# A change to a kernel

A Trainium2 kernel in raw Bass. Each change is traced through the code before it is run; then its result is given, and at the end why.

## The inputs

The reference program's inputs, by name, type and shape:

~~~text
r_dense_features: float32 [512, 128]
ids: int32 [512, 26]
tbl_0: float32 [125000, 128]
tbl_1: float32 [1250, 128]
tbl_2: float32 [1250, 128]
tbl_3: float32 [12500, 128]
tbl_4: float32 [1250, 128]
tbl_5: float32 [12500, 128]
tbl_6: float32 [12500, 128]
tbl_7: float32 [1000, 128]
tbl_8: float32 [1250, 128]
tbl_9: float32 [1250, 128]
tbl_10: float32 [12500, 128]
tbl_11: float32 [1250, 128]
tbl_12: float32 [12500, 128]
tbl_13: float32 [12500, 128]
tbl_14: float32 [1000, 128]
tbl_15: float32 [12500, 128]
tbl_16: float32 [1250, 128]
tbl_17: float32 [1000, 128]
tbl_18: float32 [1250, 128]
tbl_19: float32 [1000, 128]
tbl_20: float32 [1000, 128]
tbl_21: float32 [12500, 128]
tbl_22: float32 [1000, 128]
tbl_23: float32 [1000, 128]
tbl_24: float32 [1000, 128]
tbl_25: float32 [1000, 128]
W_top1: float32 [607, 512]
b_top1: float32 [512]
W_top2: float32 [512, 256]
b_top2: float32 [256]
W_top3: float32 [256, 1]
~~~

## The kernel

This version passes the check below.

~~~python
import concourse.bass as bass
from concourse import mybir
from contextlib import ExitStack
BATCH = 512
D = 128
P = 128
ROWS = [125000, 1250, 1250, 12500, 1250, 12500, 12500, 1000, 1250, 1250, 12500, 1250, 12500,
        12500, 1000, 12500, 1250, 1000, 1250, 1000, 1000, 12500, 1000, 1000, 1000, 1000]
NUM_SPARSE = len(ROWS)
F = NUM_SPARSE + 1
H1, H2 = 512, 256
NT = BATCH // P
ONE_HOT = [7, 14, 17, 19, 20, 22, 23]
GATHERED = [i for i in range(NUM_SPARSE) if i not in ONE_HOT]
ORDER = [0] + [i + 1 for i in ONE_HOT + GATHERED]
G0 = 1 + len(ONE_HOT)
KR = 125
CHUNKS = [ROWS[i] // KR for i in ONE_HOT]
MAXC = max(CHUNKS)
KINDS = sorted(set(CHUNKS))
GROUPS = [GATHERED[i:i + 4] for i in range(0, len(GATHERED), 4)]
NG = len(GATHERED)
AFTER_QUARTER = [[0], [1], [2], range(3, len(GROUPS))]
SPLIT_AFTER = [[0, 1], [2], [3], [4], [5], [6], [7], []]
Q = 32
SLOTS = 7
NQ = 4
QS = P // NQ
PAIR = 2 * P
PARTS = SLOTS + 1
TABLE_RING = 3
SPLIT_RING = 3
OH_RING = 4
def pair_rows():
    row = D
    for a in range(F):
        for b in range(a + 1, F):
            f, g = sorted((ORDER.index(a), ORDER.index(b)))
            yield Q * ((g - 1) // SLOTS) + f, (g - 1) % SLOTS, row
            row += 1
def dlrm_tower(nc, dense_t, idx_dram, oh_ids, tables, w1_dram, wb_dram, b1_dram, w2_dram, b2_dram, w3_dram, out):
    fp32 = mybir.dt.float32
    f32r = mybir.dt.float32r
    i32 = mybir.dt.int32
    ALU = mybir.AluOpType
    ACT = mybir.ActivationFunctionType
    ctx = ExitStack()
    with ctx:
        def sb(name, shape, dt=fp32):
            return ctx.enter_context(nc.sbuf_tensor(name, shape, dt))
        def sem(name):
            return ctx.enter_context(nc.semaphore(name))
        idx = sb("idx", [P, NT, NUM_SPARSE], i32)
        rows = sb("rows", [P, 2, NG, D])
        space = sb("space", [P, PARTS * H1])
        table = space[:, 0:TABLE_RING * MAXC * D].rearrange("p (r n) -> p r n", r=TABLE_RING)
        w1 = space[:, :].rearrange("p (c n) -> p c n", c=PARTS)
        table_hi = sb("table_hi", [P, SPLIT_RING, MAXC * D], f32r)
        table_lo = sb("table_lo", [P, SPLIT_RING, MAXC * D], f32r)
        ids_all = sb("ids_all", [P, TABLE_RING, BATCH], i32)
        ids_f = sb("ids_f", [P, 2, BATCH])
        square = sb("square", [P, BATCH])
        one = sb("one", [P, 1])
        one_hot = sb("one_hot", [P, OH_RING, BATCH], f32r)
        row_no_i = sb("row_no_i", [P, len(KINDS), MAXC], i32)
        minus_row_no = sb("minus_row_no", [P, len(KINDS)])
        row_no = sb("row_no", [P, len(KINDS), MAXC])
        ident = sb("ident", [P, P])
        e_t = sb("e_t", [D, BATCH, Q])
        dense = sb("dense", [D, BATCH])
        dense_hi = sb("dense_hi", [D, BATCH], f32r)
        dense_lo = sb("dense_lo", [D, BATCH], f32r)
        z = sb("z", [P, SLOTS, P])
        z_hi = sb("z_hi", [P, SLOTS, PAIR], f32r)
        z_lo = sb("z_lo", [P, SLOTS, PAIR], f32r)
        w1_hi = sb("w1_hi", [P, PARTS, H1], f32r)
        w1_lo = sb("w1_lo", [P, PARTS, H1], f32r)
        w2 = sb("w2", [P, H1 // P, H2])
        w3 = sb("w3", [P, H2 // P])
        b1 = sb("b1", [P, H1 // P])
        b2 = sb("b2", [P, H2 // P])
        h1 = sb("h1", [P, H1 // P, PAIR])
        h2 = square[:, :].rearrange("p (m b) -> p m b", m=H2 // P)
        y = ids_f[0:1, 0, :]
        ps = ctx.enter_context(nc.psum_tensor("ps", [P, 8 * 512], fp32))
        bank = ps[:, :].rearrange("p (k n) -> p k n", k=8)
        gram = ps[:, :].rearrange("p (k t n) -> p k t n", k=4, n=P)
        l1_bank = [4, 5, 0, 1]
        idx_in = sem("idx_in")
        dense_in = sem("dense_in")
        ids_in = [sem(f"ids_in{i}") for i in range(TABLE_RING)]
        table_in = [[sem(f"table_in{i}_{h}") for h in range(2)] for i in range(TABLE_RING)]
        w_in = sem("w_in")
        w1_in = sem("w1_in")
        rows_in = [[sem(f"rows_in{t}_{q}") for q in range(len(GROUPS))] for t in range(NT)]
        cleared = sem("cleared")
        ident_ready = sem("ident_ready")
        iota_ready = sem("iota_ready")
        row_no_ready = sem("row_no_ready")
        pad_ready = sem("pad_ready")
        z_cleared = sem("z_cleared")
        dense_ready = sem("dense_ready")
        dense_hi_ready = sem("dense_hi_ready")
        dense_lo_ready = sem("dense_lo_ready")
        w1_summed = sem("w1_summed")
        w1_hi_ready = sem("w1_hi_ready")
        w1_lo_ready = sem("w1_lo_ready")
        hi_ready = sem("hi_ready")
        lo_ready = sem("lo_ready")
        ids_f_ready = sem("ids_f_ready")
        squared = sem("squared")
        one_hot_dve = sem("one_hot_dve")
        one_hot_act = sem("one_hot_act")
        one_hot_used = sem("one_hot_used")
        transposed = sem("transposed")
        table_kept = sem("table_kept")
        kept_act = sem("kept_act")
        kept_dve = sem("kept_dve")
        gram_done = sem("gram_done")
        z_act = sem("z_act")
        z_dve = sem("z_dve")
        z_hi_ready = sem("z_hi_ready")
        z_lo_ready = sem("z_lo_ready")
        h1_done = sem("h1_done")
        h1_act = sem("h1_act")
        h1_dve = sem("h1_dve")
        h2_done = sem("h2_done")
        h2_act = sem("h2_act")
        h2_dve = sem("h2_dve")
        y_done = sem("y_done")
        y_kept = sem("y_kept")
        stored = sem("stored")
        def half_cols(k, h):
            middle = CHUNKS[k] // 2 * D
            return slice(0, middle) if h == 0 else slice(middle, CHUNKS[k] * D)
        def wait_groups(eng, n):
            eng.wait_ge(kept_act, (n + 1) // 2)
            if n >= 2:
                eng.wait_ge(kept_dve, n // 2)
        def group_places(t, q):
            f = G0 + 4 * q
            return e_t[:, t * P:(t + 1) * P, f:f + len(GROUPS[q])].rearrange("p b f -> p f b")
        def group_bank(t, q):
            n = (t * len(GROUPS) + q) % 2
            return bank[:, 6 + n, 0:P * len(GROUPS[q])].rearrange("p (f b) -> p f b", b=P)
        def take_interactions(copy, t, q, quadrants):
            two_banks = gram[:, (t % 2 * NQ + q) % 3, :, :]
            for s in quadrants:
                b0 = QS * q + s
                for j in range(4):
                    n = min(SLOTS, F - 1 - SLOTS * j)
                    g0 = F * s + 1 + SLOTS * j
                    last = copy(z[Q * j:Q * (j + 1), 0:n, b0:b0 + QS - 3:4].rearrange("p c t -> p t c"),
                                two_banks[Q * s:Q * (s + 1), :, g0:g0 + n])
            return last
        def z_cols(t, q):
            b0 = QS * q
            return slice(b0, b0 + QS), slice(t % 2 * P + b0, t % 2 * P + b0 + QS)
        block = ctx.enter_context(nc.Block())
        @block.sync
        def _(sp):
            sp.dma_start(idx[:], idx_dram).then_inc(idx_in, 16)
            for k, f in enumerate(ONE_HOT):
                slot = k % TABLE_RING
                src = tables[f].rearrange("(p c) d -> p (c d)", p=KR)
                if k >= TABLE_RING:
                    sp.wait_ge(ids_f_ready, k - TABLE_RING + 1)
                sp.dma_start(ids_all[:, slot, :], oh_ids[k:k + 1, :].partition_broadcast(P)).then_inc(ids_in[slot], 16)
                if k >= TABLE_RING:
                    sp.wait_ge(hi_ready, 2 * (k - TABLE_RING + 1))
                    sp.wait_ge(lo_ready, 2 * (k - TABLE_RING + 1))
                for h in range(2):
                    cols = half_cols(k, h)
                    sp.dma_start(table[0:112, slot, cols], src[0:112, cols]).then_inc(table_in[slot][h], 16)
                    sp.dma_start(table[112:KR, slot, cols], src[112:KR, cols]).then_inc(table_in[slot][h], 16)
                if k == 0:
                    sp.dma_start(dense[:], dense_t).then_inc(dense_in, 16)
            sp.dma_start(w2[:], w2_dram).then_inc(w_in, 16)
            sp.dma_start(w3[:], w3_dram).then_inc(w_in, 16)
            sp.dma_start(b1[:], b1_dram).then_inc(w_in, 16)
            sp.dma_start(b2[:], b2_dram).then_inc(w_in, 16)
            sp.wait_ge(hi_ready, 2 * len(ONE_HOT))
            sp.wait_ge(lo_ready, 2 * len(ONE_HOT))
            sp.dma_start(space[:], w1_dram).then_inc(w1_in, 16)
            sp.dma_start(h1[:, 0:2, :].rearrange("p n b -> p (n b)"), wb_dram).then_inc(w1_in, 16)
            sp.wait_ge(y_kept, NT // 2)
            sp.dma_start(out, y).then_inc(stored, 16)
            sp.wait_ge(stored, 16)
        @block.gpsimd
        def _(pool):
            for i, c in enumerate(KINDS):
                nc.gpsimd.iota(row_no_i[:, i, 0:c], pattern=[[1, c]], base=0, channel_multiplier=c
                               ).then_inc(iota_ready, 1)
            nc.gpsimd.memset(ident[:], 0.0).then_inc(cleared, 1)
            pool.wait_ge(cleared, 1)
            nc.gpsimd.affine_select(out=ident[:], in_=ident[:], compare_op=ALU.not_equal, fill=1.0, base=0,
                                    pattern=[[-1, P]], channel_multiplier=1).then_inc(ident_ready, 1)
            pool.wait_ge(idx_in, 16)
            for t in range(NT):
                for n, f in enumerate(GATHERED):
                    if t >= 2 and n % 4 == 0:
                        pool.wait_ge(transposed, (t - 2) * len(GROUPS) + n // 4 + 1)
                    nc.gpsimd.indirect_dma_start(
                        out=rows[:, t % 2, n, :], out_offset=None, in_=tables[f],
                        in_offset=bass.IndirectOffsetOnAxis(ap=idx[:, t, f:f + 1], axis=0),
                    ).then_inc(rows_in[t][n // 4], 16)
        @block.vector
        def _(dve):
            nc.vector.memset(e_t[:, :, F:Q], 0.0).then_inc(pad_ready, 1)
            nc.vector.memset(z[3 * Q:P, F - 1 - 3 * SLOTS:SLOTS, :], 0.0).then_inc(z_cleared, 1)
            dve.wait_ge(iota_ready, len(KINDS))
            for i, c in enumerate(KINDS):
                nc.vector.tensor_copy(row_no[:, i, 0:c], row_no_i[:, i, 0:c]).then_inc(row_no_ready, 1)
                nc.vector.tensor_scalar(minus_row_no[:, i:i + 1], row_no_i[:, i, c - 1:c], -1.0, None, ALU.mult
                                        ).then_inc(row_no_ready, 1)
            nc.vector.memset(one[:], 1.0).then_inc(row_no_ready, 1)
            dve.wait_ge(row_no_ready, 2 * len(KINDS) + 1)
            for k in range(len(ONE_HOT)):
                kind = KINDS.index(CHUNKS[k])
                for c in range(CHUNKS[k] - 1):
                    if c in (0, CHUNKS[k] // 2):
                        h = int(c > 0)
                        cols = half_cols(k, h)
                        dve.wait_ge(hi_ready, 2 * k + h + 1)
                        if k >= SPLIT_RING:
                            dve.wait_ge(one_hot_used, sum(CHUNKS[:k - SPLIT_RING + 1]))
                        nc.vector.tensor_tensor(table_lo[0:KR, k % SPLIT_RING, cols],
                                                table[0:KR, k % TABLE_RING, cols],
                                                table_hi[0:KR, k % SPLIT_RING, cols].bitcast(fp32), ALU.subtract
                                                ).then_inc(lo_ready, 1)
                        if c == 0:
                            dve.wait_ge(ids_f_ready, k + 1)
                    n = sum(CHUNKS[:k]) + c
                    if n >= OH_RING:
                        dve.wait_ge(one_hot_used, n - OH_RING + 1)
                    nc.vector.tensor_scalar(one_hot[0:KR, n % OH_RING, :], ids_f[0:KR, k % 2, :],
                                            row_no[0:KR, kind, c:c + 1], None, ALU.is_equal
                                            ).then_inc(one_hot_dve, 1)
            dve.wait_ge(dense_hi_ready, 1)
            nc.vector.tensor_tensor(dense_lo[:], dense[:], dense_hi[:].bitcast(fp32), ALU.subtract
                                    ).then_inc(dense_lo_ready, 1)
            def keep_groups(t, qs):
                for q in qs:
                    n = t * len(GROUPS) + q
                    if n % 2:
                        dve.wait_ge(transposed, n + 1)
                        nc.vector.tensor_copy(group_places(t, q), group_bank(t, q)).then_inc(kept_dve, 1)
            def z_rest(i):
                cols, pair_cols = z_cols(i // NQ, i % NQ)
                dve.wait_ge(z_hi_ready, i + 1)
                nc.vector.tensor_tensor(z_lo[:, :, pair_cols], z[:, :, cols], z_hi[:, :, pair_cols].bitcast(fp32),
                                        ALU.subtract).then_inc(z_lo_ready, 1)
            keep_groups(0, range(len(GROUPS)))
            dve.wait_ge(w1_in, 32)
            nc.vector.tensor_tensor(w1[:, SLOTS, :], w1[:, SLOTS, :], h1[:, 0:2, :].rearrange("p n b -> p (n b)"),
                                    ALU.add).then_inc(w1_summed, 1)
            for t in range(NT):
                for q in range(NQ):
                    i = NQ * t + q
                    dve.wait_ge(gram_done, i + 1)
                    if i >= NQ:
                        dve.wait_ge(z_hi_ready, i - NQ + 1)
                        dve.wait_ge(z_lo_ready, i - NQ + 1)
                    take_interactions(nc.vector.tensor_copy, t, q, (0, 1)).then_inc(z_dve, 1)
                    if t < NT - 1:
                        keep_groups(t + 1, AFTER_QUARTER[q])
                    if q or t % 2:
                        z_rest(i - 1)
                    if q == NQ - 1 and t % 2:
                        z_rest(i)
                    for c in SPLIT_AFTER[i] if t < 2 else ():
                        dve.wait_ge(w1_hi_ready, c + 1)
                        nc.vector.tensor_tensor(w1_lo[:, c, :], w1[:, c, :], w1_hi[:, c, :].bitcast(fp32),
                                                ALU.subtract).then_inc(w1_lo_ready, 1)
                if t % 2 == 0:
                    continue
                u = t // 2
                if u == 0:
                    dve.wait_ge(w_in, 16 * 4)
                for n in (1, 3):
                    dve.wait_ge(h1_done, 4 * u + n + 1)
                    nc.vector.tensor_scalar(h1[:, n, :], bank[:, l1_bank[n], 0:PAIR], b1[:, n:n + 1], 0.0,
                                            ALU.add, ALU.max).then_inc(h1_dve, 1)
                dve.wait_ge(h2_done, 2 * u + 2)
                nc.vector.tensor_scalar(h2[:, 1, :], bank[:, 3, 0:PAIR], b2[:, 1:2], 0.0, ALU.add, ALU.max
                                        ).then_inc(h2_dve, 1)
        @block.scalar
        def _(act):
            def keep_table(k):
                act.wait_ge(one_hot_used, sum(CHUNKS[:k + 1]))
                nc.scalar.copy(e_t[:, :, 1 + k], bank[:, 6 + k % 2, :]).then_inc(table_kept, 1)
            def split(k):
                slot = k % TABLE_RING
                act.wait_ge(ids_in[slot], 16 * (k // TABLE_RING + 1))
                if k >= 2:
                    act.wait_ge(one_hot_dve, sum(c - 1 for c in CHUNKS[:k - 1]))
                    act.wait_ge(one_hot_act, k - 1)
                nc.scalar.copy(ids_f[:, k % 2, :], ids_all[:, slot, :]).then_inc(ids_f_ready, 1)
                for h in range(2):
                    cols = half_cols(k, h)
                    act.wait_ge(table_in[slot][h], 32 * (k // TABLE_RING + 1))
                    if k >= SPLIT_RING:
                        act.wait_ge(one_hot_used, sum(CHUNKS[:k - SPLIT_RING + 1]))
                    nc.scalar.copy(table_hi[0:KR, k % SPLIT_RING, cols], table[0:KR, slot, cols]).then_inc(hi_ready, 1)
            split(0)
            for k in range(len(ONE_HOT)):
                if k + 1 < len(ONE_HOT):
                    split(k + 1)
                if k == 0:
                    act.wait_ge(dense_in, 16)
                    nc.scalar.copy(e_t[:, :, 0], dense[:]).then_inc(dense_ready, 1)
                    nc.scalar.copy(dense_hi[:], dense[:]).then_inc(dense_hi_ready, 1)
                    act.wait_ge(row_no_ready, 2 * len(KINDS) + 1)
                kind = KINDS.index(CHUNKS[k])
                n = sum(CHUNKS[:k + 1]) - 1
                act.wait_ge(ids_f_ready, k + 1)
                if k:
                    act.wait_ge(one_hot_act, k)
                nc.scalar.activation(square[0:KR, :], ids_f[0:KR, k % 2, :], ACT.Square,
                                     bias=minus_row_no[0:KR, kind:kind + 1]).then_inc(squared, 1)
                act.wait_ge(squared, k + 1)
                if n >= OH_RING:
                    act.wait_ge(one_hot_used, n - OH_RING + 1)
                nc.scalar.activation(one_hot[0:KR, n % OH_RING, :], square[0:KR, :], ACT.Relu,
                                     bias=one[0:KR, :], scale=-2.0).then_inc(one_hot_act, 1)
                if k >= 1:
                    keep_table(k - 1)
            keep_table(len(ONE_HOT) - 1)
            def keep_groups(t, qs):
                for q in qs:
                    n = t * len(GROUPS) + q
                    if n % 2 == 0:
                        act.wait_ge(transposed, n + 1)
                        nc.scalar.copy(group_places(t, q), group_bank(t, q)).then_inc(kept_act, 1)
            keep_groups(0, range(len(GROUPS)))
            act.wait_ge(w1_in, 32)
            act.wait_ge(w1_summed, 1)
            for t in range(NT):
                for q in range(NQ):
                    i = NQ * t + q
                    act.wait_ge(gram_done, i + 1)
                    if i >= NQ:
                        act.wait_ge(z_hi_ready, i - NQ + 1)
                        act.wait_ge(z_lo_ready, i - NQ + 1)
                    take_interactions(nc.scalar.copy, t, q, (2, 3)).then_inc(z_act, 1)
                    if t < NT - 1:
                        keep_groups(t + 1, AFTER_QUARTER[q])
                    cols, pair_cols = z_cols(t, q)
                    act.wait_ge(z_act, i + 1)
                    act.wait_ge(z_dve, i + 1)
                    if i == 0:
                        act.wait_ge(z_cleared, 1)
                    nc.scalar.copy(z_hi[:, :, pair_cols], z[:, :, cols]).then_inc(z_hi_ready, 1)
                    for c in SPLIT_AFTER[i] if t < 2 else ():
                        nc.scalar.copy(w1_hi[:, c, :], w1[:, c, :]).then_inc(w1_hi_ready, 1)
                if t % 2 == 0:
                    continue
                u = t // 2
                if u == 0:
                    act.wait_ge(w_in, 16 * 4)
                for n in (0, 2):
                    act.wait_ge(h1_done, 4 * u + n + 1)
                    nc.scalar.activation(h1[:, n, :], bank[:, l1_bank[n], 0:PAIR], ACT.Relu, bias=b1[:, n:n + 1]
                                         ).then_inc(h1_act, 1)
                act.wait_ge(h2_done, 2 * u + 1)
                nc.scalar.activation(h2[:, 0, :], bank[:, 2, 0:PAIR], ACT.Relu, bias=b2[:, 0:1]).then_inc(h2_act, 1)
                act.wait_ge(y_done, u + 1)
                nc.scalar.copy(y[:, u * PAIR:(u + 1) * PAIR], bank[0:1, 2, PAIR:2 * PAIR]).then_inc(y_kept, 1)
        @block.tensor
        def _(pe):
            n = 0
            for k in range(len(ONE_HOT)):
                if k >= 2:
                    pe.wait_ge(table_kept, k - 1)
                for c in range(CHUNKS[k]):
                    if c in (0, CHUNKS[k] // 2):
                        pe.wait_ge(hi_ready, 2 * k + int(c > 0) + 1)
                        pe.wait_ge(lo_ready, 2 * k + int(c > 0) + 1)
                    if c < CHUNKS[k] - 1:
                        pe.wait_ge(one_hot_dve, n - k + 1)
                    else:
                        pe.wait_ge(one_hot_act, k + 1)
                    rows_c = slice(c * D, (c + 1) * D)
                    nc.tensor.matmul(bank[:, 6 + k % 2, :], table_hi[0:KR, k % SPLIT_RING, rows_c],
                                     one_hot[0:KR, n % OH_RING, :], start=c == 0, stop=False)
                    nc.tensor.matmul(bank[:, 6 + k % 2, :], table_lo[0:KR, k % SPLIT_RING, rows_c],
                                     one_hot[0:KR, n % OH_RING, :], start=False, stop=c == CHUNKS[k] - 1
                                     ).then_inc(one_hot_used, 1)
                    n += 1
            pe.wait_ge(ident_ready, 1)
            pe.wait_ge(table_kept, len(ONE_HOT))
            def transpose_groups(t, qs):
                for q in qs:
                    n = t * len(GROUPS) + q
                    pe.wait_ge(rows_in[t][q], 16 * len(GROUPS[q]))
                    if n >= 2:
                        wait_groups(pe, n - 1)
                    for i in range(len(GROUPS[q])):
                        last = nc.tensor.transpose(group_bank(t, q)[:, i, :], rows[:, t % 2, 4 * q + i, :], ident[:])
                    last.then_inc(transposed, 1)
            transpose_groups(0, range(len(GROUPS)))
            for t in range(NT):
                u = t // 2
                wait_groups(pe, (t + 1) * len(GROUPS))
                if t == 0:
                    pe.wait_ge(pad_ready, 1)
                    pe.wait_ge(dense_ready, 1)
                for q in range(NQ):
                    i = t % 2 * NQ + q
                    if i >= 3:
                        pe.wait_ge(z_act, NQ * t + q - 2)
                        pe.wait_ge(z_dve, NQ * t + q - 2)
                    elif i == 1 and u:
                        pe.wait_ge(y_kept, u)
                    for g in range(QS // 4):
                        b0 = t * P + q * QS + 4 * g
                        last = nc.tensor.matmul(gram[:, i % 3, g, 0:4 * F],
                                                e_t[:, b0:b0 + 4, :].rearrange("p s f -> p (s f)"),
                                                e_t[:, b0:b0 + 4, 0:F], start=True, stop=True)
                    last.then_inc(gram_done, 1)
                    if t < NT - 1:
                        transpose_groups(t + 1, AFTER_QUARTER[q])
                if t % 2 == 0:
                    continue
                cols = slice(u * PAIR, (u + 1) * PAIR)
                def layer1(n, weights, part, x, start=False, stop=False):
                    return nc.tensor.matmul(bank[:, l1_bank[n], 0:PAIR], weights[:, part, n * P:(n + 1) * P], x,
                                            start=start, stop=stop)
                if u == 0:
                    pe.wait_ge(dense_lo_ready, 1)
                    pe.wait_ge(w1_hi_ready, PARTS)
                    pe.wait_ge(w1_lo_ready, PARTS)
                pe.wait_ge(z_act, NQ * t + 3)
                pe.wait_ge(z_dve, NQ * t + 3)
                for n in range(H1 // P):
                    layer1(n, w1_hi, SLOTS, dense_hi[:, cols], start=True)
                    layer1(n, w1_hi, SLOTS, dense_lo[:, cols])
                    layer1(n, w1_lo, SLOTS, dense_hi[:, cols])
                pe.wait_ge(z_hi_ready, NQ * (t + 1))
                for n in range(H1 // P):
                    for c in range(SLOTS):
                        layer1(n, w1_hi, c, z_hi[:, c, :])
                        layer1(n, w1_lo, c, z_hi[:, c, :])
                    if n == 0:
                        pe.wait_ge(z_lo_ready, NQ * (t + 1))
                    for c in range(SLOTS):
                        last = layer1(n, w1_hi, c, z_lo[:, c, :], stop=c == SLOTS - 1)
                    last.then_inc(h1_done, 1)
                for m in range(H2 // P):
                    for n in range(H1 // P):
                        if m == 0:
                            if n % 2 == 0:
                                pe.wait_ge(h1_act, 2 * u + n // 2 + 1)
                            else:
                                pe.wait_ge(h1_dve, 2 * u + n // 2 + 1)
                        last = nc.tensor.matmul(bank[:, 2 + m, 0:PAIR], w2[:, n, m * P:(m + 1) * P], h1[:, n, :],
                                                start=n == 0, stop=n == H1 // P - 1)
                    last.then_inc(h2_done, 1)
                y_row = bank[0:1, 2, PAIR:2 * PAIR]
                pe.wait_ge(h2_act, u + 1)
                nc.tensor.matmul(y_row, w3[:, 0:1], h2[:, 0, :], start=True, stop=False)
                pe.wait_ge(h2_dve, u + 1)
                nc.tensor.matmul(y_row, w3[:, 1:2], h2[:, 1, :], start=False, stop=True).then_inc(y_done, 1)
def kernel(**inputs):
    import numpy as np
    import concourse.bacc as bacc
    from concourse.bass_utils import run_bass_kernel_spmd
    ids = np.asarray(inputs["ids"])
    w1 = np.asarray(inputs["W_top1"])
    pairs = D + F * (F - 1) // 2
    w1_laid = np.zeros((P, PARTS, H1), w1.dtype)
    for p, c, row in pair_rows():
        w1_laid[p, c] = w1[row]
    w1_laid[:, SLOTS] = w1[0:D]
    laid_out = {
        "dense_t": np.asarray(inputs["r_dense_features"]).T,
        "idx": ids.reshape(NT, P, NUM_SPARSE).transpose(1, 0, 2),
        "oh_ids": ids.T[ONE_HOT],
        "w1": w1_laid.reshape(P, PARTS * H1),
        "wb": w1[pairs:pairs + D],
        "b1": np.asarray(inputs["b_top1"]).reshape(H1 // P, P).T,
        "w2": np.asarray(inputs["W_top2"]).reshape(H1 // P, P, H2).transpose(1, 0, 2),
        "b2": np.asarray(inputs["b_top2"]).reshape(H2 // P, P).T,
        "w3": np.asarray(inputs["W_top3"]).reshape(H2 // P, P).T,
    }
    laid_out.update({f"tbl_{i}": inputs[f"tbl_{i}"] for i in range(NUM_SPARSE)})
    nc = bacc.Bacc("TRN2", target_bir_lowering=False, num_devices=1)
    arrays, dram = {}, {}
    for name, a in laid_out.items():
        a = np.ascontiguousarray(a)
        arrays[f"in_{name}"] = a
        dram[name] = nc.dram_tensor(f"in_{name}", a.shape, mybir.dt.from_np(a.dtype), kind="ExternalInput").ap()
    out = nc.dram_tensor("out_y", (1, BATCH), mybir.dt.float32, kind="ExternalOutput").ap()
    dlrm_tower(nc, dram["dense_t"], dram["idx"], dram["oh_ids"], [dram[f"tbl_{i}"] for i in range(NUM_SPARSE)],
               dram["w1"], dram["wb"], dram["b1"], dram["w2"], dram["b2"], dram["w3"], out)
    result = run_bass_kernel_spmd(nc, [arrays], core_ids=[0])
    return result.results[0]["out_y"].reshape(BATCH, 1)
~~~

## The check

Each version is built for the chip and then run in the instruction-level simulator with its race detector on. The run must end, and the outputs must be finite and agree with the reference within bounds. A version can fail by a data race, a semaphore race, a deadlock, NaN or inf, wrong values, a read of memory that it has not written, or a refusal by the build. The simulator fills memory that was never written with NaN and refuses most reads of bytes that still belong to an earlier tile.

## Change 1, to the kernel above

~~~diff
--- before.py
+++ after.py
@@ -10,33 +10,41 @@
 F = NUM_SPARSE + 1
 H1, H2 = 512, 256
 NT = BATCH // P
-ONE_HOT = [7, 14, 17, 19, 20, 22, 23]
+ONE_HOT = [7, 14, 17, 19, 20, 22, 23, 24]
 GATHERED = [i for i in range(NUM_SPARSE) if i not in ONE_HOT]
 ORDER = [0] + [i + 1 for i in ONE_HOT + GATHERED]
 G0 = 1 + len(ONE_HOT)
 KR = 125
-CHUNKS = [ROWS[i] // KR for i in ONE_HOT]
-MAXC = max(CHUNKS)
-KINDS = sorted(set(CHUNKS))
+C = ROWS[ONE_HOT[0]] // KR
 GROUPS = [GATHERED[i:i + 4] for i in range(0, len(GATHERED), 4)]
 NG = len(GATHERED)
-AFTER_QUARTER = [[0], [1], [2], range(3, len(GROUPS))]
-SPLIT_AFTER = [[0, 1], [2], [3], [4], [5], [6], [7], []]
+AFTER_QUARTER = [[[0, 1], [2], [3, 4], []], [[0], [1], [2], [3, 4]]]
+SPLIT_AFTER = [[0], [1], [2], [3], [4], [5], [6], []]
 Q = 32
-SLOTS = 7
+SLOTS = 6
+FOLDED = F - 1 - P // Q * SLOTS
+G1 = 1 + FOLDED
 NQ = 4
 QS = P // NQ
 PAIR = 2 * P
 PARTS = SLOTS + 1
 TABLE_RING = 3
 SPLIT_RING = 3
-OH_RING = 4
+OH_RING = 6
+ACT_CHUNKS = [[C - 1] if k % 2 == 0 else [3, C - 1] for k in range(len(ONE_HOT))]
+def made_by_act(k, c):
+    return sum(map(len, ACT_CHUNKS[:k])) + len([i for i in ACT_CHUNKS[k] if i < c])
+def made_by_dve(k, c):
+    return C * k + c - made_by_act(k, c)
 def pair_rows():
     row = D
     for a in range(F):
         for b in range(a + 1, F):
             f, g = sorted((ORDER.index(a), ORDER.index(b)))
-            yield Q * ((g - 1) // SLOTS) + f, (g - 1) % SLOTS, row
+            if g < G1:
+                yield F + f, g - 1, row
+            else:
+                yield Q * ((g - G1) // SLOTS) + f, (g - G1) % SLOTS, row
             row += 1
 def dlrm_tower(nc, dense_t, idx_dram, oh_ids, tables, w1_dram, wb_dram, b1_dram, w2_dram, b2_dram, w3_dram, out):
     fp32 = mybir.dt.float32
@@ -53,18 +61,17 @@
         idx = sb("idx", [P, NT, NUM_SPARSE], i32)
         rows = sb("rows", [P, 2, NG, D])
         space = sb("space", [P, PARTS * H1])
-        table = space[:, 0:TABLE_RING * MAXC * D].rearrange("p (r n) -> p r n", r=TABLE_RING)
+        table = space[:, 0:TABLE_RING * C * D].rearrange("p (r n) -> p r n", r=TABLE_RING)
         w1 = space[:, :].rearrange("p (c n) -> p c n", c=PARTS)
-        table_hi = sb("table_hi", [P, SPLIT_RING, MAXC * D], f32r)
-        table_lo = sb("table_lo", [P, SPLIT_RING, MAXC * D], f32r)
+        table_hi = sb("table_hi", [P, SPLIT_RING, C * D], f32r)
+        table_lo = sb("table_lo", [P, SPLIT_RING, C * D], f32r)
         ids_all = sb("ids_all", [P, TABLE_RING, BATCH], i32)
-        ids_f = sb("ids_f", [P, 2, BATCH])
         square = sb("square", [P, BATCH])
         one = sb("one", [P, 1])
         one_hot = sb("one_hot", [P, OH_RING, BATCH], f32r)
-        row_no_i = sb("row_no_i", [P, len(KINDS), MAXC], i32)
-        minus_row_no = sb("minus_row_no", [P, len(KINDS)])
-        row_no = sb("row_no", [P, len(KINDS), MAXC])
+        row_no_i = sb("row_no_i", [P, C], i32)
+        row_no = sb("row_no", [P, C])
+        minus_row_no = sb("minus_row_no", [P, C])
         ident = sb("ident", [P, P])
         e_t = sb("e_t", [D, BATCH, Q])
         dense = sb("dense", [D, BATCH])
@@ -81,7 +88,7 @@
         b2 = sb("b2", [P, H2 // P])
         h1 = sb("h1", [P, H1 // P, PAIR])
         h2 = square[:, :].rearrange("p (m b) -> p m b", m=H2 // P)
-        y = ids_f[0:1, 0, :]
+        y = sb("y", [1, BATCH])
         ps = ctx.enter_context(nc.psum_tensor("ps", [P, 8 * 512], fp32))
         bank = ps[:, :].rearrange("p (k n) -> p k n", k=8)
         gram = ps[:, :].rearrange("p (k t n) -> p k t n", k=4, n=P)
@@ -98,7 +105,9 @@
         iota_ready = sem("iota_ready")
         row_no_ready = sem("row_no_ready")
         pad_ready = sem("pad_ready")
-        z_cleared = sem("z_cleared")
+        copies_ready = sem("copies_ready")
+        folded_act = sem("folded_act")
+        folded_dve = sem("folded_dve")
         dense_ready = sem("dense_ready")
         dense_hi_ready = sem("dense_hi_ready")
         dense_lo_ready = sem("dense_lo_ready")
@@ -107,7 +116,6 @@
         w1_lo_ready = sem("w1_lo_ready")
         hi_ready = sem("hi_ready")
         lo_ready = sem("lo_ready")
-        ids_f_ready = sem("ids_f_ready")
         squared = sem("squared")
         one_hot_dve = sem("one_hot_dve")
         one_hot_act = sem("one_hot_act")
@@ -130,9 +138,8 @@
         y_done = sem("y_done")
         y_kept = sem("y_kept")
         stored = sem("stored")
-        def half_cols(k, h):
-            middle = CHUNKS[k] // 2 * D
-            return slice(0, middle) if h == 0 else slice(middle, CHUNKS[k] * D)
+        def half_cols(h):
+            return slice(h * C // 2 * D, (h + 1) * C // 2 * D)
         def wait_groups(eng, n):
             eng.wait_ge(kept_act, (n + 1) // 2)
             if n >= 2:
@@ -143,15 +150,21 @@
         def group_bank(t, q):
             n = (t * len(GROUPS) + q) % 2
             return bank[:, 6 + n, 0:P * len(GROUPS[q])].rearrange("p (f b) -> p f b", b=P)
-        def take_interactions(copy, t, q, quadrants):
-            two_banks = gram[:, (t % 2 * NQ + q) % 3, :, :]
+        def take_interactions(copy, eng, folded, t, q, quadrants):
+            i = NQ * t + q
+            two_banks = gram[:, i % (2 * NQ) % 3, :, :]
+            def take(s, j, rows, g0, n):
+                b0 = QS * q + s
+                return copy(z[Q * j:Q * j + rows, 0:n, b0:b0 + QS - 3:4].rearrange("p c t -> p t c"),
+                            two_banks[Q * s:Q * s + rows, :, F * s + g0:F * s + g0 + n])
             for s in quadrants:
-                b0 = QS * q + s
-                for j in range(4):
-                    n = min(SLOTS, F - 1 - SLOTS * j)
-                    g0 = F * s + 1 + SLOTS * j
-                    last = copy(z[Q * j:Q * (j + 1), 0:n, b0:b0 + QS - 3:4].rearrange("p c t -> p t c"),
-                                two_banks[Q * s:Q * (s + 1), :, g0:g0 + n])
+                take(s, 0, Q, 1, FOLDED).then_inc(folded, 1)
+            for s in quadrants:
+                for j in range(1, 4):
+                    take(s, j, Q, G1 + SLOTS * j, SLOTS)
+            eng.wait_ge(folded, len(quadrants) * (i + 1))
+            for s in quadrants:
+                last = take(s, 0, F, G1, SLOTS)
             return last
         def z_cols(t, q):
             b0 = QS * q
@@ -164,13 +177,14 @@
                 slot = k % TABLE_RING
                 src = tables[f].rearrange("(p c) d -> p (c d)", p=KR)
                 if k >= TABLE_RING:
-                    sp.wait_ge(ids_f_ready, k - TABLE_RING + 1)
+                    sp.wait_ge(one_hot_dve, made_by_dve(k - TABLE_RING + 1, 0))
+                    sp.wait_ge(one_hot_act, made_by_act(k - TABLE_RING + 1, 0))
                 sp.dma_start(ids_all[:, slot, :], oh_ids[k:k + 1, :].partition_broadcast(P)).then_inc(ids_in[slot], 16)
                 if k >= TABLE_RING:
                     sp.wait_ge(hi_ready, 2 * (k - TABLE_RING + 1))
                     sp.wait_ge(lo_ready, 2 * (k - TABLE_RING + 1))
                 for h in range(2):
-                    cols = half_cols(k, h)
+                    cols = half_cols(h)
                     sp.dma_start(table[0:112, slot, cols], src[0:112, cols]).then_inc(table_in[slot][h], 16)
                     sp.dma_start(table[112:KR, slot, cols], src[112:KR, cols]).then_inc(table_in[slot][h], 16)
                 if k == 0:
@@ -184,13 +198,11 @@
             sp.dma_start(space[:], w1_dram).then_inc(w1_in, 16)
             sp.dma_start(h1[:, 0:2, :].rearrange("p n b -> p (n b)"), wb_dram).then_inc(w1_in, 16)
             sp.wait_ge(y_kept, NT // 2)
-            sp.dma_start(out, y).then_inc(stored, 16)
+            sp.dma_start(out, y[:]).then_inc(stored, 16)
             sp.wait_ge(stored, 16)
         @block.gpsimd
         def _(pool):
-            for i, c in enumerate(KINDS):
-                nc.gpsimd.iota(row_no_i[:, i, 0:c], pattern=[[1, c]], base=0, channel_multiplier=c
-                               ).then_inc(iota_ready, 1)
+            nc.gpsimd.iota(row_no_i[:], pattern=[[1, C]], base=0, channel_multiplier=C).then_inc(iota_ready, 1)
             nc.gpsimd.memset(ident[:], 0.0).then_inc(cleared, 1)
             pool.wait_ge(cleared, 1)
             nc.gpsimd.affine_select(out=ident[:], in_=ident[:], compare_op=ALU.not_equal, fill=1.0, base=0,
@@ -206,36 +218,37 @@
                     ).then_inc(rows_in[t][n // 4], 16)
         @block.vector
         def _(dve):
-            nc.vector.memset(e_t[:, :, F:Q], 0.0).then_inc(pad_ready, 1)
-            nc.vector.memset(z[3 * Q:P, F - 1 - 3 * SLOTS:SLOTS, :], 0.0).then_inc(z_cleared, 1)
-            dve.wait_ge(iota_ready, len(KINDS))
-            for i, c in enumerate(KINDS):
-                nc.vector.tensor_copy(row_no[:, i, 0:c], row_no_i[:, i, 0:c]).then_inc(row_no_ready, 1)
-                nc.vector.tensor_scalar(minus_row_no[:, i:i + 1], row_no_i[:, i, c - 1:c], -1.0, None, ALU.mult
-                                        ).then_inc(row_no_ready, 1)
+            nc.vector.memset(e_t[:, :, F + FOLDED:Q], 0.0).then_inc(pad_ready, 1)
+            dve.wait_ge(iota_ready, 1)
+            nc.vector.tensor_copy(row_no[:], row_no_i[:]).then_inc(row_no_ready, 1)
+            nc.vector.tensor_scalar(minus_row_no[:], row_no_i[:], -1.0, None, ALU.mult).then_inc(row_no_ready, 1)
             nc.vector.memset(one[:], 1.0).then_inc(row_no_ready, 1)
-            dve.wait_ge(row_no_ready, 2 * len(KINDS) + 1)
+            dve.wait_ge(row_no_ready, 3)
+            def table_rest(k, h):
+                cols = half_cols(h)
+                dve.wait_ge(hi_ready, 2 * k + h + 1)
+                if k >= SPLIT_RING:
+                    dve.wait_ge(one_hot_used, C * (k - SPLIT_RING + 1))
+                nc.vector.tensor_tensor(table_lo[0:KR, k % SPLIT_RING, cols], table[0:KR, k % TABLE_RING, cols],
+                                        table_hi[0:KR, k % SPLIT_RING, cols].bitcast(fp32), ALU.subtract
+                                        ).then_inc(lo_ready, 1)
             for k in range(len(ONE_HOT)):
-                kind = KINDS.index(CHUNKS[k])
-                for c in range(CHUNKS[k] - 1):
-                    if c in (0, CHUNKS[k] // 2):
-                        h = int(c > 0)
-                        cols = half_cols(k, h)
-                        dve.wait_ge(hi_ready, 2 * k + h + 1)
-                        if k >= SPLIT_RING:
-                            dve.wait_ge(one_hot_used, sum(CHUNKS[:k - SPLIT_RING + 1]))
-                        nc.vector.tensor_tensor(table_lo[0:KR, k % SPLIT_RING, cols],
-                                                table[0:KR, k % TABLE_RING, cols],
-                                                table_hi[0:KR, k % SPLIT_RING, cols].bitcast(fp32), ALU.subtract
-                                                ).then_inc(lo_ready, 1)
-                        if c == 0:
-                            dve.wait_ge(ids_f_ready, k + 1)
-                    n = sum(CHUNKS[:k]) + c
+                for c in range(C):
+                    if k == 0 and c == 2:
+                        table_rest(0, 0)
+                    if c == 3:
+                        table_rest(k, 1)
+                    if c == C - 2 and k + 1 < len(ONE_HOT):
+                        table_rest(k + 1, 0)
+                    if c in ACT_CHUNKS[k]:
+                        continue
+                    if c == 0:
+                        dve.wait_ge(ids_in[k % TABLE_RING], 16 * (k // TABLE_RING + 1))
+                    n = C * k + c
                     if n >= OH_RING:
                         dve.wait_ge(one_hot_used, n - OH_RING + 1)
-                    nc.vector.tensor_scalar(one_hot[0:KR, n % OH_RING, :], ids_f[0:KR, k % 2, :],
-                                            row_no[0:KR, kind, c:c + 1], None, ALU.is_equal
-                                            ).then_inc(one_hot_dve, 1)
+                    nc.vector.tensor_scalar(one_hot[0:KR, n % OH_RING, :], ids_all[0:KR, k % TABLE_RING, :],
+                                            row_no[0:KR, c:c + 1], None, ALU.is_equal).then_inc(one_hot_dve, 1)
             dve.wait_ge(dense_hi_ready, 1)
             nc.vector.tensor_tensor(dense_lo[:], dense[:], dense_hi[:].bitcast(fp32), ALU.subtract
                                     ).then_inc(dense_lo_ready, 1)
@@ -261,9 +274,9 @@
                     if i >= NQ:
                         dve.wait_ge(z_hi_ready, i - NQ + 1)
                         dve.wait_ge(z_lo_ready, i - NQ + 1)
-                    take_interactions(nc.vector.tensor_copy, t, q, (0, 1)).then_inc(z_dve, 1)
+                    take_interactions(nc.vector.tensor_copy, dve, folded_dve, t, q, (0, 1)).then_inc(z_dve, 1)
                     if t < NT - 1:
-                        keep_groups(t + 1, AFTER_QUARTER[q])
+                        keep_groups(t + 1, AFTER_QUARTER[t % 2][q])
                     if q or t % 2:
                         z_rest(i - 1)
                     if q == NQ - 1 and t % 2:
@@ -287,44 +300,49 @@
         @block.scalar
         def _(act):
             def keep_table(k):
-                act.wait_ge(one_hot_used, sum(CHUNKS[:k + 1]))
+                act.wait_ge(one_hot_used, C * (k + 1))
                 nc.scalar.copy(e_t[:, :, 1 + k], bank[:, 6 + k % 2, :]).then_inc(table_kept, 1)
-            def split(k):
-                slot = k % TABLE_RING
-                act.wait_ge(ids_in[slot], 16 * (k // TABLE_RING + 1))
-                if k >= 2:
-                    act.wait_ge(one_hot_dve, sum(c - 1 for c in CHUNKS[:k - 1]))
-                    act.wait_ge(one_hot_act, k - 1)
-                nc.scalar.copy(ids_f[:, k % 2, :], ids_all[:, slot, :]).then_inc(ids_f_ready, 1)
-                for h in range(2):
-                    cols = half_cols(k, h)
-                    act.wait_ge(table_in[slot][h], 32 * (k // TABLE_RING + 1))
-                    if k >= SPLIT_RING:
-                        act.wait_ge(one_hot_used, sum(CHUNKS[:k - SPLIT_RING + 1]))
-                    nc.scalar.copy(table_hi[0:KR, k % SPLIT_RING, cols], table[0:KR, slot, cols]).then_inc(hi_ready, 1)
-            split(0)
+            def round_table(k, h):
+                cols = half_cols(h)
+                act.wait_ge(table_in[k % TABLE_RING][h], 32 * (k // TABLE_RING + 1))
+                if k >= SPLIT_RING:
+                    act.wait_ge(one_hot_used, C * (k - SPLIT_RING + 1))
+                nc.scalar.copy(table_hi[0:KR, k % SPLIT_RING, cols], table[0:KR, k % TABLE_RING, cols]
+                               ).then_inc(hi_ready, 1)
+            def make_one_hot(k, c):
+                made = made_by_act(k, c)
+                if c == ACT_CHUNKS[k][0]:
+                    act.wait_ge(ids_in[k % TABLE_RING], 16 * (k // TABLE_RING + 1))
+                if made:
+                    act.wait_ge(one_hot_act, made)
+                nc.scalar.activation(square[0:KR, :], ids_all[0:KR, k % TABLE_RING, :], ACT.Square,
+                                     bias=minus_row_no[0:KR, c:c + 1]).then_inc(squared, 1)
+                n = C * k + c
+                if n >= OH_RING:
+                    act.wait_ge(one_hot_used, n - OH_RING + 1)
+                act.wait_ge(squared, made + 1)
+                nc.scalar.activation(one_hot[0:KR, n % OH_RING, :], square[0:KR, :], ACT.Relu,
+                                     bias=one[0:KR, :], scale=-2.0).then_inc(one_hot_act, 1)
+            round_table(0, 0)
+            round_table(0, 1)
+            act.wait_ge(row_no_ready, 3)
             for k in range(len(ONE_HOT)):
-                if k + 1 < len(ONE_HOT):
-                    split(k + 1)
-                if k == 0:
+                for c in ACT_CHUNKS[k]:
+                    if c == C - 1:
+                        if k >= 1:
+                            keep_table(k - 1)
+                        if k + 1 < len(ONE_HOT):
+                            round_table(k + 1, 0)
+                            round_table(k + 1, 1)
+                    make_one_hot(k, c)
+                if k == 2:
                     act.wait_ge(dense_in, 16)
                     nc.scalar.copy(e_t[:, :, 0], dense[:]).then_inc(dense_ready, 1)
+                    nc.scalar.copy(e_t[:, :, F], dense[:]).then_inc(copies_ready, 1)
+                if k == 4:
                     nc.scalar.copy(dense_hi[:], dense[:]).then_inc(dense_hi_ready, 1)
-                    act.wait_ge(row_no_ready, 2 * len(KINDS) + 1)
-                kind = KINDS.index(CHUNKS[k])
-                n = sum(CHUNKS[:k + 1]) - 1
-                act.wait_ge(ids_f_ready, k + 1)
-                if k:
-                    act.wait_ge(one_hot_act, k)
-                nc.scalar.activation(square[0:KR, :], ids_f[0:KR, k % 2, :], ACT.Square,
-                                     bias=minus_row_no[0:KR, kind:kind + 1]).then_inc(squared, 1)
-                act.wait_ge(squared, k + 1)
-                if n >= OH_RING:
-                    act.wait_ge(one_hot_used, n - OH_RING + 1)
-                nc.scalar.activation(one_hot[0:KR, n % OH_RING, :], square[0:KR, :], ACT.Relu,
-                                     bias=one[0:KR, :], scale=-2.0).then_inc(one_hot_act, 1)
-                if k >= 1:
-                    keep_table(k - 1)
+                    act.wait_ge(table_kept, 1)
+                    nc.scalar.copy(e_t[:, :, F + 1], e_t[:, :, 1]).then_inc(copies_ready, 1)
             keep_table(len(ONE_HOT) - 1)
             def keep_groups(t, qs):
                 for q in qs:
@@ -342,14 +360,12 @@
                     if i >= NQ:
                         act.wait_ge(z_hi_ready, i - NQ + 1)
                         act.wait_ge(z_lo_ready, i - NQ + 1)
-                    take_interactions(nc.scalar.copy, t, q, (2, 3)).then_inc(z_act, 1)
+                    take_interactions(nc.scalar.copy, act, folded_act, t, q, (2, 3)).then_inc(z_act, 1)
                     if t < NT - 1:
-                        keep_groups(t + 1, AFTER_QUARTER[q])
+                        keep_groups(t + 1, AFTER_QUARTER[t % 2][q])
                     cols, pair_cols = z_cols(t, q)
                     act.wait_ge(z_act, i + 1)
                     act.wait_ge(z_dve, i + 1)
-                    if i == 0:
-                        act.wait_ge(z_cleared, 1)
                     nc.scalar.copy(z_hi[:, :, pair_cols], z[:, :, cols]).then_inc(z_hi_ready, 1)
                     for c in SPLIT_AFTER[i] if t < 2 else ():
                         nc.scalar.copy(w1_hi[:, c, :], w1[:, c, :]).then_inc(w1_hi_ready, 1)
@@ -372,19 +388,19 @@
             for k in range(len(ONE_HOT)):
                 if k >= 2:
                     pe.wait_ge(table_kept, k - 1)
-                for c in range(CHUNKS[k]):
-                    if c in (0, CHUNKS[k] // 2):
+                for c in range(C):
+                    if c in (0, C // 2):
                         pe.wait_ge(hi_ready, 2 * k + int(c > 0) + 1)
                         pe.wait_ge(lo_ready, 2 * k + int(c > 0) + 1)
-                    if c < CHUNKS[k] - 1:
-                        pe.wait_ge(one_hot_dve, n - k + 1)
+                    if c in ACT_CHUNKS[k]:
+                        pe.wait_ge(one_hot_act, made_by_act(k, c) + 1)
                     else:
-                        pe.wait_ge(one_hot_act, k + 1)
+                        pe.wait_ge(one_hot_dve, made_by_dve(k, c) + 1)
                     rows_c = slice(c * D, (c + 1) * D)
                     nc.tensor.matmul(bank[:, 6 + k % 2, :], table_hi[0:KR, k % SPLIT_RING, rows_c],
                                      one_hot[0:KR, n % OH_RING, :], start=c == 0, stop=False)
                     nc.tensor.matmul(bank[:, 6 + k % 2, :], table_lo[0:KR, k % SPLIT_RING, rows_c],
-                                     one_hot[0:KR, n % OH_RING, :], start=False, stop=c == CHUNKS[k] - 1
+                                     one_hot[0:KR, n % OH_RING, :], start=False, stop=c == C - 1
                                      ).then_inc(one_hot_used, 1)
                     n += 1
             pe.wait_ge(ident_ready, 1)
@@ -405,6 +421,7 @@
                 if t == 0:
                     pe.wait_ge(pad_ready, 1)
                     pe.wait_ge(dense_ready, 1)
+                    pe.wait_ge(copies_ready, FOLDED)
                 for q in range(NQ):
                     i = t % 2 * NQ + q
                     if i >= 3:
@@ -419,7 +436,7 @@
                                                 e_t[:, b0:b0 + 4, 0:F], start=True, stop=True)
                     last.then_inc(gram_done, 1)
                     if t < NT - 1:
-                        transpose_groups(t + 1, AFTER_QUARTER[q])
+                        transpose_groups(t + 1, AFTER_QUARTER[t % 2][q])
                 if t % 2 == 0:
                     continue
                 cols = slice(u * PAIR, (u + 1) * PAIR)
~~~

### Trace

1. The diff, in order.
   - Constants: `ONE_HOT` gains 24; `C` replaces `CHUNKS`, `MAXC` and `KINDS`; `SLOTS` 7→6; `FOLDED`, `G1`, `ACT_CHUNKS` and two counters are new; `OH_RING` 4→6; `AFTER_QUARTER` and `SPLIT_AFTER` are redrawn; `pair_rows` changes.
   - Buffers: `ids_f` goes, `row_no*` become `[P, C]`, and `y` gets its own tile.
   - Semaphores: `z_cleared` and `ids_f_ready` go; `copies_ready`, `folded_act` and `folded_dve` come.
   - `take_interactions` is rewritten; `half_cols` loses `k`.
   - Sync: the `ids_all` reuse waits change. GpSimd: one iota.
   - Vector: `z` memset removed, `e_t` memset narrowed, `table_rest` added, one-hots read `ids_all`.
   - Scalar: `round_table`, `make_one_hot`, copies into `e_t` columns 27 and 28.
   - Tensor: one-hot waits and a `copies_ready` wait.

2. Constants. All eight `ONE_HOT` tables have 1000 rows, so `C` = 8. `GATHERED` has 18 entries, giving groups of 4,4,4,4,2. `FOLDED` = 26 − 24 = 2, `G1` = 3, `PARTS` = 7. `space` holds 3584 columns; the table ring takes 3·8·128 = 3072 of them. `half_cols` gives 0:512 and 512:1024. Both `AFTER_QUARTER` rows name groups 0..4 once, and `SPLIT_AFTER` names parts 0..6 once. Removed `ids_f`, one fewer slot and one fewer part outweigh two extra one-hot slots, so space falls.

3. Can the one-hot phase deadlock? ACT rounds table 0, then at k=0, c=7 rounds table 1 and waits `one_hot_used` ≥ 2. DVE makes chunks 0 and 1, does `table_rest(0, 0)` before chunk 2 and `table_rest(0, 1)` before chunk 3. PE can use chunk 0 once `lo_ready` is 1. At c=6 DVE waits `hi_ready` 3, for which ACT needs nothing from DVE but `row_no_ready` 3, raised before DVE's chunks. At k=1, ACT makes chunk n=11 after `one_hot_used` 6, chunks 0 to 5 of k=0, each made by DVE; then `keep_table(0)` needs 8, and chunk 7 was already made.
   A middle trip: at k=2, c=6 DVE waits `hi_ready` 7, from `round_table(3, 0)`, behind `keep_table(1)` at `one_hot_used` 16. The k=1 chunks are already issued by both engines, and SP's third-slot reuse needs `hi_ready` 2, `lo_ready` 2, `one_hot_dve` made_by_dve(1, 0) = 7 and `one_hot_act` 1. All are reached. The last trip, k=7, has no `table_rest(8, 0)`. No cycle.

4. Are the shared rings safe? Both makers wait `one_hot_used, n - OH_RING + 1` before slot n % 6. `square` is overwritten only after `act.wait_ge(one_hot_act, made)` and read after `act.wait_ge(squared, made + 1)`. `ids_all` is replaced only after all DVE and ACT chunks of its table. `table_hi` reuse waits `C * (k - SPLIT_RING + 1)` matmuls, which themselves waited for `lo_ready`. On PE, k=1, c=4 waits `one_hot_dve` ≥ made_by_dve(1, 4)+1: 12 − 2 = 10, plus 1 = 11; DVE has made 7 + chunks 0,1,2,4 = 11. Agrees.

5. Are the new operands legal and written? `ids_all` is int32 read by VectorE and ScalarE; the Trainium skill says VectorE converts integer operands to fp32 internally, exact below 2^24, and ids are below 1000. ScalarE already copied this int32 buffer in the first version. `row_no` and `minus_row_no` are written whole from an iota covering all 8 columns, guarded by `row_no_ready` 3 on both readers.

6. `e_t` columns. The memset covers 29:32. Column 27 is copied from `dense` after `dense_in`; column 28 is copied from column 1 after `table_kept` 1, posted at k=1, before the k=4 trip. PE waits `copies_ready` 2 and `pad_ready`. Columns 0..31 are all written before the first gram matmul.

7. Does the layout of weights match? For g=1, f=0: partition 27, slot 0. For g=2: partitions 27 and 28, slot 1. Gram rows 27 and 28 of each sample are features 0 and 1 again, so those are the wanted products. g=3..8 sit at partitions 0..26, slots 0..5; g=9..26 at blocks 1..3. The mapping holds.

8. Which elements of `z` does `take_interactions` write? For s, first `take(s, 0, Q, 1, FOLDED)`: `z[0:32, 0:2, ...]`. Then j=1,2,3: `z[32:128, 0:6, ...]`, columns 9..14, 15..20, 21..26. Then `take(s, 0, F, G1, SLOTS)`: `z[0:27, 0:6, ...]`, after the `folded` wait of 2·(i+1), which orders the overlap. The union over block 0 is partitions 0..26 with slots 0..5, and partitions 27..31 with slots 0..1 only.
   What writes partitions 27..31, slots 2..5? The four samples s and all quarters repeat the same partitions and slots, since s moves only the batch column. The sole other writer of `z` was `nc.vector.memset(z[3 * Q:P, ...])`, now removed with `z_cleared`; it covered other partitions anyway. `z` is its own `sb("z", [P, SLOTS, P])`, with no alias. Those 5 × 4 × 128 elements are never written.

9. Are they read? `nc.scalar.copy(z_hi[:, :, pair_cols], z[:, :, cols])` takes every partition and every slot, at i=0 already, with cols 0:32. `z_rest` reads them again. Then `layer1(n, w1_hi, c, z_hi[:, c, :])` contracts all 128 partitions for c=0..5. The weights there are zero from `np.zeros`, but with NaN in the unwritten bytes 0·NaN is NaN, so every layer 1 output of c=2..5 becomes NaN. The zero rows do not protect the sum.

10. Does something earlier fail? Transposes: t=0, q=0 does n=5 and 6; n=6 needs kept groups 0..4, done before. q=2's n=9 needs n=7 kept by DVE after quarter 1, reached. Gram banks 0..5 and group banks 6,7 keep their earlier guards. `y` is written by ACT and stored after `y_kept` 2. Nothing fails before quarter 0's `z_hi` copy.

11. Forecast. The rings, counts and folded ordering close. The hole at `z[27:32, 2:6, :]` is certain on every schedule. Its cause is a read of never-written bytes; those are filled with NaN rather than refused, so the expected form is NaN arising at the first `z_hi` copy and spreading into layer 1. A report worded as an unwritten read is the near alternative.

Verdict before the run: it produces NaN or inf (chance of passing: 3 in 100).

### Result

The version read memory that it had not written, or went out of bounds.

~~~text
RuntimeError: Attempt to read data for sbuf tensor z (id: 23) accessed memory that's partially uninitialized
~~~

## Trying a fix

Steps 8 and 9 found this: the message names `z`, whose partitions 27 to 31, slots 2 to 5, have no writer before the `z_hi` copy. A repair can write zeros there from an aligned start, ordered before the overlapping takes on both engines.

~~~diff
--- before.py
+++ after.py
@@ -106,4 +106,5 @@
         row_no_ready = sem("row_no_ready")
         pad_ready = sem("pad_ready")
+        z_cleared = sem("z_cleared")
         copies_ready = sem("copies_ready")
         folded_act = sem("folded_act")
@@ -154,4 +155,6 @@
             i = NQ * t + q
             two_banks = gram[:, i % (2 * NQ) % 3, :, :]
+            if i == 0:
+                eng.wait_ge(z_cleared, 1)
             def take(s, j, rows, g0, n):
                 b0 = QS * q + s
@@ -220,4 +223,5 @@
         def _(dve):
             nc.vector.memset(e_t[:, :, F + FOLDED:Q], 0.0).then_inc(pad_ready, 1)
+            nc.vector.memset(z[0:Q, FOLDED:SLOTS, :], 0.0).then_inc(z_cleared, 1)
             dve.wait_ge(iota_ready, 1)
             nc.vector.tensor_copy(row_no[:], row_no_i[:]).then_inc(row_no_ready, 1)
~~~

The memset covers `z[0:32, 2:6, :]`; the first takes cover slots 0 and 1 of the same partitions, so block 0 is whole. Both engines wait for `z_cleared` at i = 0, before the last take rewrites partitions 0 to 26, so neither overlap races. The wait cannot deadlock, since the memset needs nothing. No buffer grows. A later fault hidden by the early stop is the remaining risk, and it looks small. Chance of passing: 90 in 100.

The patched version passed the check.

The run confirms that the build accepts the patch and that the `z` read no longer fails; the patched version was not run on a chip. It cures the fault and keeps the re-tiling. The `z_cleared` wait also holds the first takes, which do not overlap the memset; it could stand just before the last takes. No run tested either engine's wait alone.

## Why change 1 failed

A copy may read only what has been written, so the takes and clears of a buffer must together cover its widest reader. The refusal of a partly unwritten read comes from the message. Before the change, the takes filled blocks 0 to 2 completely, and the memset with its `z_cleared` wait covered block 3's spare slots. After it, block 3 has no spare slots, so the removed memset is not what is missing: the hole is in block 0, where the last take writes only `F` = 27 of the 32 partitions and the first take fills only slots 0 and 1 of the other five.

On a chip (not run), weights there are zero by `np.zeros`, so finite leftovers add nothing, but a NaN or inf pattern would spoil layer 1.

The trace in hindsight. The forecast was right that the version fails, and the cause was right, but it named NaN as the form, and the result is a refused read. Step 8 decided it. Step 11 is false: "those are filled with NaN rather than refused"; the message shows the simulator refusing the read, so the NaN outputs that step 9 derives did not arise. It did keep the unwritten read as the near alternative. Step 3 is false in "third-slot reuse": the values it lists (2, 2, 7, 1) belong to k = 3, whose slot is 3 % 3 = 0. The patched version's pass supports the closures of deadlock, ring reuse and `e_t` coverage for the simulator.

To carry over. When a change re-tiles a buffer, whether or not it also drops a clearing memset, take the union of the remaining writes by partition and slot and compare it with the widest read; zero weights do not make an unwritten operand acceptable to this checker.
